# Deeper buffering of the split support weights, with a new semaphore that releases the high half of the adjacency tile to ScalarE earlier

A Trainium2 kernel in raw Bass, reviewed for correctness before it was run.

## The reference

~~~python
import numpy as np
import jax
import jax.numpy as jnp
def _softmax(x, axis=-1):
    return jax.nn.softmax(x, axis=axis)
def _gelu(x):
    return jax.nn.gelu(x, approximate=True)
def _silu(x):
    return jax.nn.silu(x)
def _sigmoid(x):
    return jax.nn.sigmoid(x)
def _layernorm(x, axis=-1, eps=1e-05):
    m = jnp.mean(x, axis=axis, keepdims=True)
    v = jnp.var(x, axis=axis, keepdims=True)
    return (x - m) / jnp.sqrt(v + eps)
def _scatter_add(tgt, idx, src, axis=0):
    return tgt.at[idx].add(src)
def _segment_sum(src, seg, n):
    return jax.ops.segment_sum(src, seg, n)
kernel_name = 'mk_adj_preln_d1_adj_r2_4ea8b2'
def setup_inputs(seed: int=0):
    np.random.seed(seed)
    _w = jnp.asarray
    def _rec_inputs():
        import jax
        import jax.numpy as jnp
        _gk = jax.random.key(seed)
        x = -0.0002928 + 1 * jax.random.normal(jax.random.fold_in(_gk, 1), (8192, 128), jnp.float32)
        _w = (1.0 + jnp.arange(8192, dtype=jnp.float32)) ** (-0.5)
        _w = _w / _w.mean()
        _pij = jnp.clip(0.000488281 * _w[:, None] * _w[None, :], 0.0, 1.0)
        _a = jax.random.uniform(jax.random.fold_in(_gk, 2), (8192, 8192)) < _pij
        _a = jnp.logical_or(_a, jnp.eye(8192, dtype=bool))
        _af = _a.astype(jnp.float32)
        _af = _af * jax.random.uniform(jax.random.fold_in(_gk, 3), (8192, 8192), jnp.float32, 0.05, 1)
        adj = _af
        return (x, adj)
    x, adj = _rec_inputs()
    def _L0_gnn_setup():
        import jax, jax.numpy as jnp
        import numpy as np
        N, D_IN, D_OUT = (8192, 128, 128)
        key = jax.random.key(seed)
        k1, k2, k3, k4 = jax.random.split(key, 4)
        x = jax.random.normal(k1, (N, D_IN), dtype=jnp.float32)
        adj = jax.random.uniform(k2, (N, N), dtype=jnp.float32)
        W = jax.random.normal(k3, (D_IN, D_OUT), dtype=jnp.float32) / np.sqrt(D_IN)
        b = jax.random.normal(k4, (D_OUT,), dtype=jnp.float32) * 0.01
        return {'x': x, 'adj': adj, 'W': W, 'b': b}
    _L0_gnn_all = _L0_gnn_setup()
    _L0_gnn_in = {k: v for k, v in _L0_gnn_all.items() if k in ('W', 'b')}
    del _L0_gnn_all
    return {'x': x, 'adj': adj, 'L0_gnn_W': _L0_gnn_in['W'], 'L0_gnn_b': _L0_gnn_in['b']}
def reference(x, adj, L0_gnn_W, L0_gnn_b):
    import jax
    import jax.numpy as jnp
    def _L0_gnn_ref(x, adj, W, b):
        import jax, jax.numpy as jnp
        import numpy as np
        N, D_IN, D_OUT = (8192, 128, 128)
        support = jnp.matmul(x, W)
        out = jnp.matmul(adj, support) + b
        return jax.nn.relu(out)
    h = jnp.maximum(_layernorm(x, axis=-1), 0.0)
    x = x + _L0_gnn_ref(h, adj, L0_gnn_W, L0_gnn_b)
    return x
_drawn_inputs = setup_inputs
def setup_inputs(seed=0):
    import zlib
    import numpy as np
    out = dict(_drawn_inputs(seed))
    spreads = {}
    factors = {'L0_gnn_b': 8.0}
    for name, (base, spread) in spreads.items():
        noise = np.random.default_rng([zlib.crc32(name.encode()), seed]).standard_normal(out[name].shape)
        drawn = base * np.exp(spread * noise) if base else spread * noise
        out[name] = jnp.asarray(drawn.astype(out[name].dtype))
    for name, factor in factors.items():
        out[name] = (out[name] * factor).astype(out[name].dtype)
    return out
~~~

## The kernel before

This version passed the check below.

~~~python
from contextlib import ExitStack
import concourse.bass as bass
from concourse import mybir
P = 128
BANK = 512
N = 8192
TILES = N // P
COL_BLOCKS = N // BANK
PSUM_BANKS = 8
UNROLL = BANK // P
ROUNDS = TILES // UNROLL
WIDTHS = [6, 6, 4]
FIRST_BLOCK = [0, 6, 12]
ADJ_SLOTS = UNROLL
SPLIT_SLOTS = 2
DRAINED = [[4, 2, 0, 0], [2, 2, 2, 0]]
STORED_LATE = range(3, FIRST_BLOCK[-1])
CENTER_BANK, SUPPORT_BANK = 6, 7
EPS = 1e-5
ALU = mybir.AluOpType
ACT = mybir.ActivationFunctionType
F32 = mybir.dt.float32
F32R = mybir.dt.float32r
def gnn_layer(nc, x_blocks, adj_groups, W, b, out_blocks):
    assert sum(WIDTHS) == COL_BLOCKS and ADJ_SLOTS == UNROLL
    with ExitStack() as ctx:
        def sb(name, shape, dt=F32):
            return ctx.enter_context(nc.sbuf_tensor(name, shape, dt))
        def sem(name):
            return ctx.enter_context(nc.semaphore(name))
        widest = max(WIDTHS) * BANK
        xT = sb("xT", [P, COL_BLOCKS, BANK])
        support = sb("support", [P, TILES, P])
        adj_tile = sb("adj_tile", [P, ADJ_SLOTS, widest])
        adj_high = sb("adj_high", [P, SPLIT_SLOTS, widest], F32R)
        adj_low = sb("adj_low", [P, SPLIT_SLOTS, widest], F32R)
        sup_high = sb("sup_high", [P, SPLIT_SLOTS, P], F32R)
        sup_low = sb("sup_low", [P, SPLIT_SLOTS, P], F32R)
        W_sb = sb("W_sb", [P, P])
        bias = sb("bias", [P, 1])
        centering = sb("centering", [P, P])
        mean_col = sb("mean_col", [P, 1])
        minus_half = sb("minus_half", [P, UNROLL])
        squares = sb("squares", [P, BANK])
        rectified = sb("rectified", [P, BANK])
        var_eps = sb("var_eps", [P, UNROLL])
        rstd = sb("rstd", [P, UNROLL])
        relu_out = sb("relu_out", [P, 2, BANK])
        banks = ctx.enter_context(nc.psum_tensor("banks", [P, PSUM_BANKS, BANK], F32))
        centered_ps = banks[:, CENTER_BANK, :]
        var_ps = banks[:, CENTER_BANK, 0:UNROLL]
        support_ps = banks[:, SUPPORT_BANK, :]
        adj_landed = [sem(f"adj_landed{s}") for s in range(ADJ_SLOTS)]
        piece_landed = [sem(f"piece_landed{c}") for c in range(WIDTHS[-1])]
        piece_high = sem("piece_high")
        piece_low = sem("piece_low")
        piece_products = sem("piece_products")
        x_landed = sem("x_landed")
        params_landed = sem("params_landed")
        centering_zeroed = sem("centering_zeroed")
        constants_ready = sem("constants_ready")
        high_ready = sem("high_ready")
        low_ready = sem("low_ready")
        sup_low_ready = sem("sup_low_ready")
        products_done = sem("products_done")
        centered = sem("centered")
        squared = sem("squared")
        rectified_ready = sem("rectified_ready")
        projected = sem("projected")
        var_ready = sem("var_ready")
        rstd_ready = sem("rstd_ready")
        support_ready = sem("support_ready")
        bank_drained = sem("bank_drained")
        output_ready = sem("output_ready")
        early_stored = sem("early_stored")
        late_stored = sem("late_stored")
        banks_stored = sem("banks_stored")
        block = ctx.enter_context(nc.Block())
        def in_all_groups(eng, round_steps):
            round_steps(0, 0, True, True)
            with eng.Fori(1, ROUNDS - 2) as k:
                round_steps(0, k, True, True)
            round_steps(0, ROUNDS - 2, True, False)
            round_steps(0, ROUNDS - 1, False, False)
            for g in range(1, len(WIDTHS)):
                round_steps(g, 0, False, False)
                with eng.Fori(1, ROUNDS - 1) as k:
                    round_steps(g, k, False, False)
                round_steps(g, ROUNDS - 1, False, False)
        def step_of(g, k, r):
            return k * UNROLL + (g * TILES + r)
        def landed_count(g, k):
            return k * 16 + 16 * (g * ROUNDS + 1)
        def is_last(g, k, r):
            return g == len(WIDTHS) - 1 and isinstance(k, int) and k == ROUNDS - 1 and r == UNROLL - 1
        def drained_after(g, k, r):
            if g == 0 or not isinstance(k, int) or k > 0:
                return range(0)
            counts = DRAINED[g - 1]
            assert sum(counts) == WIDTHS[g - 1]
            first = FIRST_BLOCK[g - 1] + sum(counts[:r])
            return range(first, first + counts[r])
        @block.sync
        def _(sp):
            sp.dma_start(xT[:, 0, :], x_blocks[0]).then_inc(x_landed, 16)
            sp.dma_start(W_sb[:, :], W).then_inc(params_landed, 16)
            sp.dma_start(bias[:, :], b).then_inc(params_landed, 16)
            def load_x(n):
                sp.wait_ge(x_landed, n * 16)
                sp.dma_start(xT[:, bass.ds(n, 1), :], x_blocks[bass.ds(n, 1)].rearrange("o p c -> p o c"))\
                  .then_inc(x_landed, 16)
            def loads(g, k, stage_b, stage_a):
                width = WIDTHS[g] * BANK
                first = g == 0 and isinstance(k, int) and k == 0
                for r in range(UNROLL):
                    if first and r == 1:
                        load_x(1)
                    if g == 1 and r == 0 and isinstance(k, int) and k == ROUNDS - 1:
                        sp.wait_ge(output_ready, STORED_LATE[0])
                        early = slice(0, STORED_LATE[0])
                        sp.dma_start(out_blocks[early].rearrange("n p c -> p n c"), xT[:, early, :])\
                          .then_inc(early_stored, 16)
                    if r == 2 and stage_a:
                        load_x(k + 2)
                    if not first:
                        sp.wait_ge(low_ready, step_of(g, k, r) - (ADJ_SLOTS - 1))
                    if is_last(g, k, r):
                        for c in range(WIDTHS[g]):
                            cols = slice(c * BANK, (c + 1) * BANK)
                            sp.dma_start(adj_tile[:, r, cols], adj_groups[g][TILES - 1][:, cols])\
                              .then_inc(piece_landed[c], 16)
                        continue
                    sp.dma_start(adj_tile[:, r:r + 1, 0:width],
                                 adj_groups[g][bass.ds(k * UNROLL + r, 1)].rearrange("o p c -> p o c"))\
                      .then_inc(adj_landed[r], 16)
            in_all_groups(sp, loads)
            sp.wait_ge(output_ready, STORED_LATE[-1] + 1)
            late = slice(STORED_LATE[0], STORED_LATE[-1] + 1)
            sp.dma_start(out_blocks[late].rearrange("n p c -> p n c"), xT[:, late, :])\
              .then_inc(late_stored, 16)
            for n in range(FIRST_BLOCK[-1], COL_BLOCKS):
                sp.wait_ge(output_ready, n + 1)
                sp.dma_start(out_blocks[n], xT[:, n, :]).then_inc(banks_stored, 16)
            sp.wait_ge(early_stored, 16)
            sp.wait_ge(late_stored, 16)
            sp.wait_ge(banks_stored, 16 * WIDTHS[-1])
        @block.gpsimd
        def _(pool):
            nc.gpsimd.memset(centering[:, :], -1.0 / P).then_inc(centering_zeroed, 1)
            nc.gpsimd.memset(mean_col[:, :], 1.0 / P).then_inc(constants_ready, 1)
            nc.gpsimd.memset(minus_half[:, :], -0.5).then_inc(constants_ready, 1)
            pool.wait_ge(centering_zeroed, 1)
            nc.gpsimd.affine_select(out=centering[:, :], in_=centering[:, :], compare_op=ALU.not_equal,
                                    fill=1.0 - 1.0 / P, base=0, pattern=[[-1, P]],
                                    channel_multiplier=1).then_inc(constants_ready, 1)
            pool.wait_ge(constants_ready, 3)
            def inverse_deviation(n):
                pool.wait_ge(var_ready, n + 1)
                if not (isinstance(n, int) and n == 0):
                    pool.wait_ge(support_ready, n)
                nc.gpsimd.tensor_tensor(rstd[:, :], var_eps[:, :], minus_half[:, :], ALU.pow)\
                    .then_inc(rstd_ready, 1)
            inverse_deviation(0)
            with pool.Fori(1, ROUNDS) as n:
                inverse_deviation(n)
        @block.scalar
        def _(act):
            def square(n):
                act.wait_ge(rectified_ready, n + 1)
                nc.scalar.activation(squares[:, :], centered_ps, ACT.Square).then_inc(squared, 1)
            def drain(n):
                if n >= 2:
                    act.wait_ge(output_ready, n - 1)
                nc.scalar.activation(relu_out[:, n % 2, :], banks[:, n % PSUM_BANKS, :], ACT.Relu,
                                     bias=bias[:, 0:1]).then_inc(bank_drained, 1)
            def round_high(g, k, stage_b, stage_a):
                start = isinstance(k, int) and k == 0
                width = WIDTHS[g] * BANK
                if g == 0:
                    act.wait_ge(support_ready, k + 1)
                for r in range(UNROLL):
                    t = step_of(g, k, r)
                    if not (g == 0 and start and r < SPLIT_SLOTS):
                        act.wait_ge(products_done, t - (SPLIT_SLOTS - 1))
                    slot = r % SPLIT_SLOTS
                    nc.scalar.activation(sup_high[:, slot:slot + 1, :],
                                         support[:, bass.ds(k * UNROLL + r, 1), :],
                                         ACT.Copy).then_inc(high_ready, 1)
                    if not is_last(g, k, r):
                        act.wait_ge(adj_landed[r], landed_count(g, k))
                    if is_last(g, k, r):
                        for c in range(WIDTHS[g]):
                            cols = slice(c * BANK, (c + 1) * BANK)
                            act.wait_ge(piece_landed[c], 16)
                            nc.scalar.activation(adj_high[:, r % SPLIT_SLOTS, cols],
                                                 adj_tile[:, r, cols], ACT.Copy).then_inc(piece_high, 1)
                        continue
                    nc.scalar.activation(adj_high[:, r % SPLIT_SLOTS, 0:width], adj_tile[:, r, 0:width],
                                         ACT.Copy).then_inc(high_ready, 1)
                    if stage_a and r == 3:
                        square(k + 2)
                    for n in drained_after(g, k, r):
                        act.wait_ge(products_done, g * TILES)
                        drain(n)
            square(0)
            act.wait_ge(params_landed, 32)
            square(1)
            in_all_groups(act, round_high)
            for c in range(WIDTHS[-1]):
                act.wait_ge(piece_products, c + 1)
                drain(FIRST_BLOCK[-1] + c)
        @block.vector
        def _(dve):
            def rectify(n):
                dve.wait_ge(centered, n + 1)
                nc.vector.tensor_scalar(rectified[:, :], centered_ps, 0.0, None, ALU.max)\
                    .then_inc(rectified_ready, 1)
            def variance(n):
                dve.wait_ge(projected, n + 1)
                nc.vector.tensor_scalar(var_eps[:, :], var_ps, EPS, None, ALU.add).then_inc(var_ready, 1)
            def scale_support(n):
                dve.wait_ge(rstd_ready, n + 1)
                nc.vector.tensor_tensor(support[:, bass.ds(n * UNROLL, UNROLL), :],
                                        support_ps.rearrange("p (t d) -> p t d", d=P),
                                        rstd[:, :].rearrange("p (t o) -> p t o", o=1)
                                        .to_broadcast([P, UNROLL, P]), ALU.mult)\
                    .then_inc(support_ready, 1)
            def add_x(n):
                dve.wait_ge(bank_drained, n + 1)
                nc.vector.tensor_tensor(xT[:, n, :], xT[:, n, :], relu_out[:, n % 2, :], ALU.add)\
                    .then_inc(output_ready, 1)
            def round_low(g, k, stage_b, stage_a):
                width = WIDTHS[g] * BANK
                for r in range(UNROLL):
                    dve.wait_ge(high_ready, step_of(g, k, r) * 2 + 1)
                    slot = r % SPLIT_SLOTS
                    nc.vector.tensor_tensor(sup_low[:, slot:slot + 1, :],
                                            support[:, bass.ds(k * UNROLL + r, 1), :],
                                            sup_high[:, slot:slot + 1, :].bitcast(F32),
                                            ALU.subtract).then_inc(sup_low_ready, 1)
                    if is_last(g, k, r):
                        for c in range(WIDTHS[g]):
                            cols = slice(c * BANK, (c + 1) * BANK)
                            dve.wait_ge(piece_high, c + 1)
                            nc.vector.tensor_tensor(adj_low[:, r % SPLIT_SLOTS, cols],
                                                    adj_tile[:, r, cols],
                                                    adj_high[:, r % SPLIT_SLOTS, cols].bitcast(F32),
                                                    ALU.subtract).then_inc(piece_low, 1)
                        continue
                    dve.wait_ge(high_ready, step_of(g, k, r) * 2 + 2)
                    nc.vector.tensor_tensor(adj_low[:, r % SPLIT_SLOTS, 0:width], adj_tile[:, r, 0:width],
                                            adj_high[:, r % SPLIT_SLOTS, 0:width].bitcast(F32),
                                            ALU.subtract).then_inc(low_ready, 1)
                    if stage_b and r == 1:
                        variance(k + 1)
                    if stage_b and r == 2:
                        scale_support(k + 1)
                    if stage_a and r == 2:
                        rectify(k + 2)
                    for n in drained_after(g, k, r):
                        add_x(n)
            rectify(0)
            variance(0)
            scale_support(0)
            rectify(1)
            in_all_groups(dve, round_low)
            for n in range(FIRST_BLOCK[-1], COL_BLOCKS):
                add_x(n)
        @block.tensor
        def _(pe):
            def center(n):
                pe.wait_ge(x_landed, n * 16 + 16)
                if not (isinstance(n, int) and n == 0):
                    pe.wait_ge(var_ready, n)
                nc.tensor.matmul(banks[:, CENTER_BANK:CENTER_BANK + 1, :], centering[:, :],
                                 xT[:, bass.ds(n, 1), :], start=True, stop=True).then_inc(centered, 1)
            def project(n):
                pe.wait_ge(squared, n + 1)
                if not (isinstance(n, int) and n == 0):
                    pe.wait_ge(support_ready, n)
                for i in range(UNROLL):
                    nc.tensor.matmul(var_ps[:, i:i + 1], squares[:, i * P:(i + 1) * P], mean_col[:, :],
                                     start=True, stop=True)
                for i in range(UNROLL):
                    last = nc.tensor.matmul(support_ps[:, i * P:(i + 1) * P],
                                            rectified[:, i * P:(i + 1) * P], W_sb[:, :],
                                            start=True, stop=True)
                last.then_inc(projected, 1)
            def round_products(g, k, stage_b, stage_a):
                start, end = (isinstance(k, int) and k == edge for edge in (0, ROUNDS - 1))
                for r in range(UNROLL):
                    t = step_of(g, k, r)
                    opens, closes = start and r == 0, end and r == UNROLL - 1
                    if stage_a and r == 2:
                        center(k + 2)
                    parts = [(sup_high, adj_high), (sup_low, adj_high), (sup_high, adj_low)]
                    if is_last(g, k, r):
                        for c in range(WIDTHS[g]):
                            for i, (sup, adj) in enumerate(parts):
                                if i == 0:
                                    pe.wait_ge(piece_high, c + 1)
                                if i == 1 and c == 0:
                                    pe.wait_ge(sup_low_ready, t + 1)
                                if i == 2:
                                    pe.wait_ge(piece_low, c + 1)
                                last = nc.tensor.matmul(banks[:, (FIRST_BLOCK[g] + c) % PSUM_BANKS, :],
                                                        sup[:, r % SPLIT_SLOTS, :],
                                                        adj[:, r % SPLIT_SLOTS, c * BANK:(c + 1) * BANK],
                                                        start=False, stop=i == 2)
                            last.then_inc(piece_products, 1)
                        continue
                    pe.wait_ge(high_ready, t * 2 + 2)
                    for i, (sup, adj) in enumerate(parts):
                        if i == 1:
                            pe.wait_ge(sup_low_ready, t + 1)
                        if i == 2:
                            pe.wait_ge(low_ready, t + 1)
                        for c in range(WIDTHS[g]):
                            n = FIRST_BLOCK[g] + c
                            if opens and i == 0 and n >= PSUM_BANKS:
                                pe.wait_ge(bank_drained, n - PSUM_BANKS + 1)
                            last = nc.tensor.matmul(banks[:, n % PSUM_BANKS, :], sup[:, r % SPLIT_SLOTS, :],
                                                    adj[:, r % SPLIT_SLOTS, c * BANK:(c + 1) * BANK],
                                                    start=opens and i == 0, stop=closes and i == 2)
                    last.then_inc(products_done, 1)
                if stage_a:
                    project(k + 2)
            pe.wait_ge(constants_ready, 3)
            center(0)
            pe.wait_ge(params_landed, 32)
            project(0)
            center(1)
            project(1)
            in_all_groups(pe, round_products)
def kernel(x, adj, L0_gnn_W, L0_gnn_b):
    import numpy as np
    import concourse.bacc as bacc
    from concourse.bass_utils import run_bass_kernel_spmd
    nc = bacc.Bacc("TRN2", target_bir_lowering=False, num_devices=1)
    x, adj = np.asarray(x), np.asarray(adj)
    arrays = {
        "x_blocks": np.ascontiguousarray(x.T.reshape(P, COL_BLOCKS, BANK).transpose(1, 0, 2)),
        "W": np.ascontiguousarray(L0_gnn_W),
        "b": np.ascontiguousarray(L0_gnn_b).reshape(P, 1),
    }
    for g, (first, width) in enumerate(zip(FIRST_BLOCK, WIDTHS)):
        rows = adj[first * BANK:(first + width) * BANK]
        arrays[f"adj{g}"] = np.ascontiguousarray(rows.T).reshape(TILES, P, width * BANK)
    ap = {name: nc.dram_tensor(name, a.shape, F32, kind="ExternalInput").ap() for name, a in arrays.items()}
    out = nc.dram_tensor("out_blocks", (COL_BLOCKS, P, BANK), F32, kind="ExternalOutput").ap()
    gnn_layer(nc, ap["x_blocks"], [ap[f"adj{g}"] for g in range(len(WIDTHS))], ap["W"], ap["b"], out)
    result = run_bass_kernel_spmd(nc, [arrays], core_ids=[0]).results[0]["out_blocks"]
    return np.ascontiguousarray(result.transpose(0, 2, 1)).reshape(N, P)
~~~

## The change

The change gives `sup_high` and `sup_low` four slots each, so the small weight copies of a step can be made before the large adjacency buffers are free. ScalarE now waits on a new semaphore, `high_used`, which TensorE raises after the two products that read `adj_high`, instead of waiting for all three products of the step. VectorE takes over the wait on `products_done`, which protects `adj_low`. The aim is to let ScalarE round the next adjacency tile while TensorE is still on the third product.

~~~diff
--- before.py
+++ after.py
@@ -12,8 +12,9 @@
 WIDTHS = [6, 6, 4]
 FIRST_BLOCK = [0, 6, 12]
 ADJ_SLOTS = UNROLL
 SPLIT_SLOTS = 2
+WEIGHT_SLOTS = UNROLL
 DRAINED = [[4, 2, 0, 0], [2, 2, 2, 0]]
 STORED_LATE = range(3, FIRST_BLOCK[-1])
 CENTER_BANK, SUPPORT_BANK = 6, 7
 EPS = 1e-5
@@ -21,9 +22,9 @@
 ACT = mybir.ActivationFunctionType
 F32 = mybir.dt.float32
 F32R = mybir.dt.float32r
 def gnn_layer(nc, x_blocks, adj_groups, W, b, out_blocks):
-    assert sum(WIDTHS) == COL_BLOCKS and ADJ_SLOTS == UNROLL
+    assert sum(WIDTHS) == COL_BLOCKS and ADJ_SLOTS == WEIGHT_SLOTS == UNROLL
     with ExitStack() as ctx:
         def sb(name, shape, dt=F32):
             return ctx.enter_context(nc.sbuf_tensor(name, shape, dt))
         def sem(name):
@@ -33,10 +34,10 @@
         support = sb("support", [P, TILES, P])
         adj_tile = sb("adj_tile", [P, ADJ_SLOTS, widest])
         adj_high = sb("adj_high", [P, SPLIT_SLOTS, widest], F32R)
         adj_low = sb("adj_low", [P, SPLIT_SLOTS, widest], F32R)
-        sup_high = sb("sup_high", [P, SPLIT_SLOTS, P], F32R)
-        sup_low = sb("sup_low", [P, SPLIT_SLOTS, P], F32R)
+        sup_high = sb("sup_high", [P, WEIGHT_SLOTS, P], F32R)
+        sup_low = sb("sup_low", [P, WEIGHT_SLOTS, P], F32R)
         W_sb = sb("W_sb", [P, P])
         bias = sb("bias", [P, 1])
         centering = sb("centering", [P, P])
         mean_col = sb("mean_col", [P, 1])
@@ -61,8 +62,9 @@
         constants_ready = sem("constants_ready")
         high_ready = sem("high_ready")
         low_ready = sem("low_ready")
         sup_low_ready = sem("sup_low_ready")
+        high_used = sem("high_used")
         products_done = sem("products_done")
         centered = sem("centered")
         squared = sem("squared")
         rectified_ready = sem("rectified_ready")
@@ -179,14 +181,13 @@
                 if g == 0:
                     act.wait_ge(support_ready, k + 1)
                 for r in range(UNROLL):
                     t = step_of(g, k, r)
-                    if not (g == 0 and start and r < SPLIT_SLOTS):
-                        act.wait_ge(products_done, t - (SPLIT_SLOTS - 1))
-                    slot = r % SPLIT_SLOTS
-                    nc.scalar.activation(sup_high[:, slot:slot + 1, :],
+                    nc.scalar.activation(sup_high[:, r:r + 1, :],
                                          support[:, bass.ds(k * UNROLL + r, 1), :],
                                          ACT.Copy).then_inc(high_ready, 1)
+                    if not (g == 0 and start and r < SPLIT_SLOTS):
+                        act.wait_ge(high_used, t - (SPLIT_SLOTS - 1))
                     if not is_last(g, k, r):
                         act.wait_ge(adj_landed[r], landed_count(g, k))
                     if is_last(g, k, r):
                         for c in range(WIDTHS[g]):
@@ -229,16 +230,19 @@
                 dve.wait_ge(bank_drained, n + 1)
                 nc.vector.tensor_tensor(xT[:, n, :], xT[:, n, :], relu_out[:, n % 2, :], ALU.add)\
                     .then_inc(output_ready, 1)
             def round_low(g, k, stage_b, stage_a):
+                start = isinstance(k, int) and k == 0
                 width = WIDTHS[g] * BANK
                 for r in range(UNROLL):
-                    dve.wait_ge(high_ready, step_of(g, k, r) * 2 + 1)
-                    slot = r % SPLIT_SLOTS
-                    nc.vector.tensor_tensor(sup_low[:, slot:slot + 1, :],
+                    t = step_of(g, k, r)
+                    dve.wait_ge(high_ready, t * 2 + 1)
+                    nc.vector.tensor_tensor(sup_low[:, r:r + 1, :],
                                             support[:, bass.ds(k * UNROLL + r, 1), :],
-                                            sup_high[:, slot:slot + 1, :].bitcast(F32),
+                                            sup_high[:, r:r + 1, :].bitcast(F32),
                                             ALU.subtract).then_inc(sup_low_ready, 1)
+                    if not (g == 0 and start and r < SPLIT_SLOTS):
+                        dve.wait_ge(products_done, t - (SPLIT_SLOTS - 1))
                     if is_last(g, k, r):
                         for c in range(WIDTHS[g]):
                             cols = slice(c * BANK, (c + 1) * BANK)
                             dve.wait_ge(piece_high, c + 1)
@@ -246,9 +250,9 @@
                                                     adj_tile[:, r, cols],
                                                     adj_high[:, r % SPLIT_SLOTS, cols].bitcast(F32),
                                                     ALU.subtract).then_inc(piece_low, 1)
                         continue
-                    dve.wait_ge(high_ready, step_of(g, k, r) * 2 + 2)
+                    dve.wait_ge(high_ready, t * 2 + 2)
                     nc.vector.tensor_tensor(adj_low[:, r % SPLIT_SLOTS, 0:width], adj_tile[:, r, 0:width],
                                             adj_high[:, r % SPLIT_SLOTS, 0:width].bitcast(F32),
                                             ALU.subtract).then_inc(low_ready, 1)
                     if stage_b and r == 1:
@@ -303,9 +307,9 @@
                                     pe.wait_ge(sup_low_ready, t + 1)
                                 if i == 2:
                                     pe.wait_ge(piece_low, c + 1)
                                 last = nc.tensor.matmul(banks[:, (FIRST_BLOCK[g] + c) % PSUM_BANKS, :],
-                                                        sup[:, r % SPLIT_SLOTS, :],
+                                                        sup[:, r, :],
                                                         adj[:, r % SPLIT_SLOTS, c * BANK:(c + 1) * BANK],
                                                         start=False, stop=i == 2)
                             last.then_inc(piece_products, 1)
                         continue
@@ -318,11 +322,13 @@
                         for c in range(WIDTHS[g]):
                             n = FIRST_BLOCK[g] + c
                             if opens and i == 0 and n >= PSUM_BANKS:
                                 pe.wait_ge(bank_drained, n - PSUM_BANKS + 1)
-                            last = nc.tensor.matmul(banks[:, n % PSUM_BANKS, :], sup[:, r % SPLIT_SLOTS, :],
+                            last = nc.tensor.matmul(banks[:, n % PSUM_BANKS, :], sup[:, r, :],
                                                     adj[:, r % SPLIT_SLOTS, c * BANK:(c + 1) * BANK],
                                                     start=opens and i == 0, stop=closes and i == 2)
+                        if i == 1:
+                            last.then_inc(high_used, 1)
                     last.then_inc(products_done, 1)
                 if stage_a:
                     project(k + 2)
             pe.wait_ge(constants_ready, 3)
~~~

## The check

The check is the build for the chip, then a run in the instruction-level simulator with its race detector on. The run must end, and the outputs must be finite and agree with the reference within bounds. The ways it can end:

A. it passes
B. a data race: two accesses to the same memory (SBUF, PSUM or DRAM) that nothing orders, a PSUM bank conflict among them
C. a semaphore race: a wait that different increments can meet, or an increment or clear that is not ordered with a wait and can change what the wait sees
D. deadlock or hang: instructions wait on each other for ever, whether the build finds the cycle, the simulator stops, or the run times out
E. NaN or inf turns up in an output or on the way
F. wrong values: finite, but they differ from the reference by more than the check allows
G. a read of memory that was never written or still holds another tile's data, or an access out of bounds
H. the build refuses the kernel: no space, an operand or instruction that the hardware rules do not allow, or a check of the builder such as low-precision accumulation
I. the chip stops the program with an error

## The review, before the run

Notation: step t uses weight slot r and split slot r % 2. ACT(t) writes `adj_high`, DVE(t) writes `adj_low` from it, and PE(t) has parts 0, 1 and 2.

**sup_high, four slots.** ACT writes slot r at step t before its wait at t. At step t-1 it waited for `high_used` >= t-2, so part 1 of PE(t-3) is complete. PE runs in order, so all of PE(t-4), including part 2, is complete. VectorE's read of that slot at t-4 precedes `sup_low_ready`, on which part 1 waits. First reuse is t=4, where step 3 waited for 2. Safe.

**sup_low, four slots.** DVE at step t-1 waited for `products_done` >= t-2, so steps 0..t-3 are finished. The reader at t-4 is done. Safe.

**adj_low, two slots.** `dve.wait_ge(products_done, t - (SPLIT_SLOTS - 1))` stands before both the ordinary write and the pieces, so PE(t-2) part 2 has finished. Safe.

**adj_tile, four slots.** SP still waits for `low_ready` >= t-3, so DVE(t-4) has read the tile. ACT's read precedes it through `high_ready`. Safe.

**adj_high, two slots.** This place deserves the least trust. The slot has two kinds of reader: PE parts 0 and 1, and VectorE's `adj_tile - adj_high` subtract. The old wait on `products_done` covered both, because part 2 of PE(t-2) itself waited for `low_ready` >= t-1. The new `act.wait_ge(high_used, t - (SPLIT_SLOTS - 1))` is met at the end of part 1. Before that point PE(t-2) has waited for `high_ready` and `sup_low_ready` >= t-1, but not yet for `low_ready` >= t-1. VectorE issues the `sup_low` subtract of a step before its `adj_low` subtract, so `sup_low_ready` proves only that the `adj_low` subtract of t-3 is done.

With numbers: at t=2 in group 0, ACT waits for `high_used` >= 1, met by the last part-1 matmul of step 0. It then overwrites `adj_high` slot 0. DVE(0) may still be reading slot 0 for `adj_low`.

Other paths that could order the two:
- `adj_landed[2]` in the first round follows no `low_ready` wait (`if not first`). Later it carries only `low_ready` >= t-3, two steps short.
- `support_ready` at the start of a group-0 round and `square(k + 2)` follow DVE work of r=2, so they can cover only the write at the next r=0. They give nothing for t=2 or t=3.
- `output_ready` inside `drain` reaches ACT only in the first rounds of groups 1 and 2, and in the drains after the last step.

No line orders DVE(0) before ACT(2). The window is also real in time: the subtract covers 3072 fp32 elements, about 3.3 µs at one element per VectorE cycle. Part 1 can end while it runs, although the tile DMA may hide this in some steps. The last step has the same gap: its pieces go to slot 1, which DVE(189) reads.

**Counts.** `high_used` gets one increment per ordinary step, 191 in all; the last wait is for 190. `products_done` also reaches 191, and DVE's last wait is for 190. Each has one incrementing engine, so no wait has ambiguous increments.

**Deadlock.** ACT(t) needs PE(t-2) part 1, which needs `sup_low` of t-2. That needs DVE to get past t-3, which needs PE(t-5). Everything points backwards. The drains in steps 64 and 128 keep their order, and `bank_drained` reaches 4 and 8 as PE requires.

**Space and shapes.** The three large splits and tiles, `xT` and `support` come to 160 KiB per partition. The weights are now 4 KiB and the rest is small, which fits. Both tensors are indexed by r in 0..3, and every slot is written before it is read.

**PSUM and numerics.** Banks, start flags and the three-part split are untouched.

The missing edge is a write-after-read on `adj_high` between ScalarE and VectorE, present from step 2 onwards. A detector that follows ordering should report it before any comparison of values.

A 6%, B 87%, C 1%, D 2%, E 0.5%, F 2%, G 0.5%, H 0.5%, I 0.5%.

Forecast: B

## The result

The version failed with a data race.

~~~text
RaceCondition: Single-core race (core 0)
WRITE(adj_high) without proper synchronization with prior op READ(adj_high) which is DVE instruction #6, but this WRITE is only synchronized with DVE instructions through #5.
Prior Instruction I-697 : DVE TensorTensor wait:S[high_ready]>=2 out=[dt.float32r@adj_low_set:[[6144, 128], [1, 3072]]] in=[dt.float32@adj_tile_set:[[12288, 128], [1, 3072]], dt.float32@adj_high_set:[[6144, 128], [1, 3072]]] op=AluOpType.subtract  update:S[low_ready]++1
Current Instruction I-325 : ACT Activation wait:S[adj_landed2]>=16 out=[dt.float32r@adj_high_set:[[6144, 128], [1, 3072]]] in=[dt.float32@adj_tile_set+6144:[[12288, 128], [1, 3072]], 0, 1, 0] func=ActivationFunctionType.Copy  update:S[high_ready]++1
~~~

## The repair

A later version passed the same check. Against the failing version:

~~~diff
--- before.py
+++ after.py
@@ -186,6 +186,7 @@
                                          support[:, bass.ds(k * UNROLL + r, 1), :],
                                          ACT.Copy).then_inc(high_ready, 1)
                     if not (g == 0 and start and r < SPLIT_SLOTS):
+                        act.wait_ge(low_ready, t - (SPLIT_SLOTS - 1))
                         act.wait_ge(high_used, t - (SPLIT_SLOTS - 1))
                     if not is_last(g, k, r):
                         act.wait_ge(adj_landed[r], landed_count(g, k))
~~~

## Why

**The two accesses.** The prior instruction is a VectorE subtract into `adj_low`, with `wait:S[high_ready]>=2`. The code waits for `t * 2 + 2`, so t = 0. It reads `adj_high` at offset 0, which is slot 0.

The current instruction is a ScalarE copy into the same slot. It reads `adj_tile+6144`, which is slot 2 of 3072 elements. Its wait, `adj_landed2` >= 16, is `landed_count(0, 0)` with r = 2, so t = 2. ScalarE is refilling `adj_high` slot 0 for step 2, and nothing orders this after VectorE's step-0 read.

**Why the checker stops at #5.** Counting VectorE data instructions from one, without waits, #1 to #4 are `rectify(0)`, `variance(0)`, `scale_support(0)` and `rectify(1)`. #5 is the step-0 subtract into `sup_low`, and #6 is the step-0 subtract into `adj_low`.

Before the copy of step 2, ScalarE executes `act.wait_ge(high_used, t - (SPLIT_SLOTS - 1))`, which is `high_used` >= 1. TensorE raises it on the last matmul of `i == 1` in step 0. By then TensorE has waited for `high_ready` >= 2 and `sup_low_ready` >= 1. The second wait proves that #5 finished. #6 raises `low_ready`, and TensorE waits for that only at `i == 2`, after the increment of `high_used`. The chain ends one VectorE instruction too early.

`adj_landed[2]` does not close the gap. In the first round its load follows no `low_ready` wait, because of `if not first:`.

**Why the earlier version passed.** From step 2 on, ScalarE waited for `products_done` >= t-1 before it wrote anything for step t. That increment comes after part 2 of step t-2, and part 2 had waited for `low_ready` >= t-1. So the old wait also covered VectorE's read of `adj_high`, although it does not name VectorE. `high_used` counts only the TensorE reads of the buffer.

**The repair.** The single added line is `act.wait_ge(low_ready, t - (SPLIT_SLOTS - 1))`. Each ordinary step raises `low_ready` once, so a value of t-1 means the subtracts of steps 0 to t-2 are done. For step 2 that is `low_ready` >= 1, raised by #6 itself. For the last step, 191, it is 190. The subtract of step 189, the previous user of slot 1, is then finished, and 191 increments exist in all.

This cures the fault, because it waits for the completion of the reader that was left out. The `high_used` wait must stay: `low_ready` >= t-1 does not cover TensorE's reads in parts 0 and 1 of step t-2. The new wait makes no cycle by count. VectorE's subtract of step t-2 needs ScalarE's copy of t-2 and `products_done` >= t-3, both earlier. The repaired version passed.

**Not involved.** The four slots of `sup_high` and `sup_low`, the `sup[:, r, :]` indexing and VectorE's new `products_done` wait were left as they were in the passing version.

**Not settled.** The output shown holds one report, so which later steps would also have been reported is not shown. From the code, some steps with r = 0 in group 0 were ordered by another path, through `square(k + 2)` and `support_ready`. No run shown gives values computed with the race, or the time saved by the repaired version.

## On a chip

Nothing on the chip would hold ScalarE back until VectorE's read is done: the Trainium skill's page "Trainium Architecture — The Big Picture" calls unsynchronised concurrent access to one memory a real hazard, and a subtract that met new `adj_high` data would put a wrong residue into `adj_low`. Whether it happens depends on timing: VectorE should start first, since its waits are met before TensorE's part 1 ends, and by the clocks on that page, if both engines move one element per cycle in ascending order, ScalarE gains only 0.24 element per ns on it, so the read may usually stay ahead. Not run.

## The review in hindsight

The review was right in letter, place and mechanism. The deciding step was to list every reader of the buffer whose release had changed: "The slot has two kinds of reader: PE parts 0 and 1, and VectorE's `adj_tile - adj_high` subtract." It then asked which of the two each wait covers, and saw that the old wait reached VectorE's subtract through part 2's wait on `low_ready`. Its numbers, step 2 against step 0 in slot 0, agree with the message.

There is one point left open and one small flaw. "The window is also real in time" shows that the two instructions may overlap, which is not yet corruption. Both walk the slot in the same order and the reader should start first, so the question for values is whether the writer overtakes, and that was not worked out. Also, "present from step 2 onwards" is too wide, since the review itself had found that `square(k + 2)` and `support_ready` can cover the write at r = 0 in group 0. Neither affects the forecast.

## What to carry to other kernels

When a wait is replaced by one that fires earlier, list every reader of the buffer on every engine and check that the new wait, with the others in place, still reaches each of them. A late semaphore may protect a reader it does not name, because its producer had itself waited for that reader. If the early semaphore drops such a reader, add a direct wait on the reader's own completion count, as the repair does with `low_ready`, and check the counts and possible cycles again.
